# First version of a hand-synchronised raw Bass kernel for a two-branch graph layer (attention plus GCN, gated) with residual and layer norm, software-pipelined over 26 row tiles

A Trainium2 kernel in raw Bass, reviewed for correctness before it was run.

## The reference

~~~python
import numpy as np
import jax
import jax.numpy as jnp
def _softmax(x, axis=-1):
    return jax.nn.softmax(x, axis=axis)
def _gelu(x):
    return jax.nn.gelu(x, approximate=True)
def _silu(x):
    return jax.nn.silu(x)
def _sigmoid(x):
    return jax.nn.sigmoid(x)
def _layernorm(x, axis=-1, eps=1e-5):
    m = jnp.mean(x, axis=axis, keepdims=True)
    v = jnp.var(x, axis=axis, keepdims=True)
    return (x - m) / jnp.sqrt(v + eps)
def _scatter_add(tgt, idx, src, axis=0):
    return tgt.at[idx].add(src)
def _segment_sum(src, seg, n):
    return jax.ops.segment_sum(src, seg, n)
kernel_name = 'mk_adj_resnorm_d1_adj_512_d124f0'
def setup_inputs(seed: int = 0):
    np.random.seed(seed)
    _w = jnp.asarray
    def _rec_inputs():
        import jax
        import jax.numpy as jnp
        _gk = jax.random.key(seed)
        x = -0.0005963 + 1.001 * jax.random.normal(jax.random.fold_in(_gk, 1), (3327, 512), jnp.float32)
        _w = (1.0 + jnp.arange(3327, dtype=jnp.float32)) ** -0.5
        _w = _w / _w.mean()
        _pij = jnp.clip(0.00480914 * _w[:, None] * _w[None, :], 0.0, 1.0)
        _a = jax.random.uniform(jax.random.fold_in(_gk, 2), (3327, 3327)) < _pij
        _af = _a.astype(jnp.float32)
        adj = _af
        return x, adj
    x, adj = _rec_inputs()
    def _L0_gnn_setup():
        import jax, jax.numpy as jnp
        import numpy as np
        N = 6144
        D_IN = 512
        D_OUT = 512
        DENSITY = 0.005
        key = jax.random.key(seed)
        ks = jax.random.split(key, 12)
        x = jax.random.normal(ks[0], (N, D_IN), dtype=jnp.float32)
        adj_a = (jax.random.uniform(ks[1], (N, N)) < DENSITY).astype(jnp.float32)
        adj_b = (jax.random.uniform(ks[2], (N, N)) < DENSITY).astype(jnp.float32)
        W_sa = jax.random.normal(ks[3], (D_IN, D_OUT), dtype=jnp.float32) * (1.414 / np.sqrt(D_IN + D_OUT))
        a_sa = jax.random.normal(ks[4], (1, 2 * D_OUT), dtype=jnp.float32) * (1.414 / np.sqrt(1 + 2 * D_OUT))
        stdv = 1.0 / np.sqrt(D_OUT)
        W_gcnb = jax.random.uniform(ks[5], (D_IN, D_OUT), minval=-stdv, maxval=stdv, dtype=jnp.float32)
        b_gcnb = jax.random.uniform(ks[6], (D_OUT,), minval=-stdv, maxval=stdv, dtype=jnp.float32)
        s = 1.0 / np.sqrt(2 * D_IN)
        Wa = jax.random.uniform(ks[7], (1, 2 * D_IN), minval=-s, maxval=s, dtype=jnp.float32)
        ba = jax.random.uniform(ks[8], (1,), minval=-s, maxval=s, dtype=jnp.float32)
        Wb = jax.random.uniform(ks[9], (1, 2 * D_IN), minval=-s, maxval=s, dtype=jnp.float32)
        bb = jax.random.uniform(ks[10], (1,), minval=-s, maxval=s, dtype=jnp.float32)
        return {'x': x, 'adj_a': adj_a, 'adj_b': adj_b, 'W_sa': W_sa, 'a_sa': a_sa, 'W_gcnb': W_gcnb, 'b_gcnb': b_gcnb, 'Wa': Wa, 'ba': ba, 'Wb': Wb, 'bb': bb}
    _L0_gnn_all = _L0_gnn_setup()
    _L0_gnn_in = {k: v for k, v in _L0_gnn_all.items() if k in ('W_sa', 'a_sa', 'W_gcnb', 'b_gcnb', 'Wa', 'ba', 'Wb', 'bb', )}
    del _L0_gnn_all
    return {
        "x": x,
        "adj": adj,
        "L0_gnn_W_sa": _L0_gnn_in["W_sa"],
        "L0_gnn_a_sa": _L0_gnn_in["a_sa"],
        "L0_gnn_W_gcnb": _L0_gnn_in["W_gcnb"],
        "L0_gnn_b_gcnb": _L0_gnn_in["b_gcnb"],
        "L0_gnn_Wa": _L0_gnn_in["Wa"],
        "L0_gnn_ba": _L0_gnn_in["ba"],
        "L0_gnn_Wb": _L0_gnn_in["Wb"],
        "L0_gnn_bb": _L0_gnn_in["bb"],
    }
def reference(x, adj, L0_gnn_W_sa, L0_gnn_a_sa, L0_gnn_W_gcnb, L0_gnn_b_gcnb, L0_gnn_Wa, L0_gnn_ba, L0_gnn_Wb, L0_gnn_bb):
    import jax
    import jax.numpy as jnp
    def _L0_gnn_ref(x, adj_a, adj_b, W_sa, a_sa, W_gcnb, b_gcnb, Wa, ba, Wb, bb):
        import jax, jax.numpy as jnp
        import numpy as np
        N = 6144
        D_IN = 512
        D_OUT = 512
        DENSITY = 0.005
        type_sum_a = adj_a @ x
        type_sum_b = adj_b @ x
        attn_a = jax.nn.sigmoid(jnp.concatenate([type_sum_a, x], axis=1) @ Wa.T + ba)
        attn_b = jax.nn.sigmoid(jnp.concatenate([type_sum_b, x], axis=1) @ Wb.T + bb)
        h = x @ W_sa
        Hd = h.shape[1]
        s_left = h @ a_sa[0, :Hd]
        s_right = h @ a_sa[0, Hd:]
        scores = s_left[:, None] + s_right[None, :]
        e = jnp.where(adj_a != 0, jnp.exp(-jax.nn.leaky_relu(scores, 0.01)), 0.0)
        attn = e / (jnp.sum(e, axis=1, keepdims=True) + 1e-05)
        x_a = attn @ h
        x_b = adj_b @ (x @ W_gcnb) + b_gcnb
        return jax.nn.sigmoid(attn_a * x_a + attn_b * x_b)
    x = _layernorm(x + _L0_gnn_ref(x, adj, adj, L0_gnn_W_sa, L0_gnn_a_sa, L0_gnn_W_gcnb, L0_gnn_b_gcnb, L0_gnn_Wa, L0_gnn_ba, L0_gnn_Wb, L0_gnn_bb), axis=-1)
    return x
_drawn_inputs = setup_inputs
def setup_inputs(seed=0):
    import zlib
    import numpy as np
    out = dict(_drawn_inputs(seed))
    spreads = {}
    factors = {'L0_gnn_a_sa': 3.283, 'L0_gnn_b_gcnb': 21.63, 'L0_gnn_Wa': 3.196}
    for name, (base, spread) in spreads.items():
        noise = np.random.default_rng([zlib.crc32(name.encode()), seed]).standard_normal(out[name].shape)
        drawn = base * np.exp(spread * noise) if base else spread * noise
        out[name] = jnp.asarray(drawn.astype(out[name].dtype))
    for name, factor in factors.items():
        out[name] = (out[name] * factor).astype(out[name].dtype)
    return out
~~~

## The kernel

A first version; none has passed the check yet.

The kernel keeps x and both weight matrices in SBUF as float32r hi/lo pairs and streams the transposed adjacency in six chunks per row tile. It aggregates x before projecting, so attention and GCN share one projection of the scaled sums. Scores are split as exp(-0.01·l) · exp(-0.99·relu(l+r) - 0.01·r), with the row factor applied after aggregation. Row tiles are pipelined across the five engines: tile t aggregates while t-1 is gated and projected, t-2 is normalised and stored, and the row terms of t+1 are prepared, with parity-indexed buffers and explicit semaphores.

~~~python
from contextlib import ExitStack
import concourse.bass as bass
from concourse import mybir
ALU = mybir.AluOpType
ACT = mybir.ActivationFunctionType
AX_X = mybir.AxisListType.X
F32 = mybir.dt.float32
F32R = mybir.dt.float32r
BF16 = mybir.dt.bfloat16
P = 128
SLOPE = 0.01
EPS_ATTN = 1e-5
EPS_NORM = 1e-5
RING = 3
E_RING = 2
STAGES = 4
def chunks_of(tiles):
    sizes = [5, 4, 4, 5, 4, 4]
    assert sum(sizes) == tiles and len(sizes) % RING == 0 and len(sizes) % E_RING == 0
    return [(sum(sizes[:c]), n) for c, n in enumerate(sizes)]
def adj_resnorm_kernel(nc, x, adj_t, w_sa, a_sa, w_gcnb, b_gcnb, wa, ba, wb, bb, out):
    TILES, _, D = x.shape
    KT = D // P
    CHUNKS = chunks_of(TILES)
    NC = len(CHUNKS)
    LAST = TILES - 1
    NST = KT + TILES + KT
    assert TILES % 2 == 0
    with ExitStack() as ctx:
        def sb(name, shape, dt=F32):
            return ctx.enter_context(nc.sbuf_tensor(name, shape, dt))
        def psum(name, shape):
            return ctx.enter_context(nc.psum_tensor(name, shape, F32))
        def sem(name):
            return ctx.enter_context(nc.semaphore(name))
        x_hi = sb("x_hi", [P, TILES, D], F32R)
        x_lo = sb("x_lo", [P, TILES, D], F32R)
        w_hi = sb("w_hi", [P, 2, KT, D], F32R)
        w_lo = sb("w_lo", [P, 2, KT, D], F32R)
        width = [CHUNKS[s][1] for s in range(RING)]
        adj = [sb(f"adj{s}", [P, width[s], P]) for s in range(RING)]
        adj_r = [sb(f"adj_r{s}", [P, width[s], P], F32R) for s in range(RING)]
        e_hi = [sb(f"e_hi{s}", [P, width[s], P], F32R) for s in range(RING)]
        e_lo = [sb(f"e_lo{s}", [P, width[s], P], F32R) for s in range(RING)]
        e_raw = [sb(f"e_raw{s}", [P, max(width), P]) for s in range(E_RING)]
        esum = sb("esum", [P, 2, NC, P])
        zt_hi = sb("zt_hi", [P, 2, D], F32R)
        zt_lo = sb("zt_lo", [P, 2, D], F32R)
        work = sb("work", [P, STAGES, D])
        stage = [work[:, n, :] for n in range(STAGES)]
        zs = work[:, 0:2, :]
        y = [work[:, 2, :], work[:, 3, :]]
        x_row = sb("x_row", [P, D])
        product = sb("product", [P, D], BF16)
        a_row = [x_row[:, :], sb("a_right", [P, D])[:, :]]
        v_l = sb("v_l", [P, D])
        v_r = a_row[1]
        w_gate = sb("w_gate", [P, 2, 2, D])
        bias_row = v_r
        ident = sb("ident", [P, P])
        ones = sb("ones", [P, P])
        diag = sb("diag", [P, P])
        l_row = sb("l_row", [P, 2, P])
        r_col = sb("r_col", [P, TILES])
        r_neg = sb("r_neg", [P, TILES])
        v_col = sb("v_col", [P, 2, KT])
        gate_bias = sb("gate_bias", [P, 2])
        l_col = sb("l_col", [P, 2])
        gate_x = sb("gate_x", [P, 2, 2])
        gate_z = sb("gate_z", [P, 2])
        denom = sb("denom", [P, 2, 4])
        inverse = sb("inverse", [P, 2, 4])
        row_w = sb("row_w", [P, 2])
        alpha = sb("alpha", [P, 2])
        stats = sb("stats", [P, 6])
        moments = sb("moments", [P, 2, 2])
        var_eps = sb("var_eps", [P, 1])
        half = sb("half", [P, 1])
        newton = sb("newton", [P, 4])
        rstd = sb("rstd", [P, 2])
        z1 = [psum(f"z1_{n}", [P, D]) for n in range(2)]
        z2 = [psum(f"z2_{n}", [P, D]) for n in range(2)]
        zt = [psum(f"zt_{n}", [P, D]) for n in range(2)]
        proj = psum("proj", [P, D])
        misc = psum("misc", [P, D])
        l_psum = misc[:, 0:P]
        den_psum = misc[:, P:P + 1]
        staged = [sem(f"staged{n}") for n in range(STAGES)]
        vectors = sem("vectors")
        a_loaded = sem("a_loaded")
        bias_loaded = sem("bias_loaded")
        adj_loaded = [sem(f"adj_loaded{s}") for s in range(RING)]
        stored = [sem(f"stored{n}") for n in range(2)]
        ident_zero, ident_ready = sem("ident_zero"), sem("ident_ready")
        ones_ready = sem("ones_ready")
        v_dots, v_spread, v_ready = sem("v_dots"), sem("v_spread"), sem("v_ready")
        w_hi_ready, w_lo_ready = sem("w_hi_ready"), sem("w_lo_ready")
        x_hi_ready, r_dot, r_ready, x_lo_ready = sem("x_hi_ready"), sem("r_dot"), sem("r_ready"), sem("x_lo_ready")
        bias_neg = sem("bias_neg")
        row_joined, row_dots, diag_ready = sem("row_joined"), sem("row_dots"), sem("diag_ready")
        l_spread, l_ready = sem("l_spread"), sem("l_ready")
        relu_done, exp_done, adj_r_ready = sem("relu_done"), sem("exp_done"), sem("adj_r_ready")
        masked, e_hi_ready, e_lo_ready, esum_ready = sem("masked"), sem("e_hi_ready"), sem("e_lo_ready"), sem("esum_ready")
        chunk_used, den_ready = sem("chunk_used"), sem("den_ready")
        z_dots, gate_exp = sem("z_dots"), sem("gate_exp")
        denoms, inverses, alpha_ready, zs_ready = sem("denoms"), sem("inverses"), sem("alpha_ready"), sem("zs_ready")
        zt_ready, zt_hi_ready, zt_lo_ready = sem("zt_ready"), sem("zt_hi_ready"), sem("zt_lo_ready")
        proj_ready, u_ready, tanh_ready = sem("proj_ready"), sem("u_ready"), sem("tanh_ready")
        y_steps, moments_ready = sem("y_steps"), sem("moments_ready")
        half_ready, rstd_steps, rstd_ready, y_ready = sem("half_ready"), sem("rstd_steps"), sem("rstd_ready"), sem("y_ready")
        block = ctx.enter_context(nc.Block())
        def since(eng, s, value):
            if not isinstance(value, int) or value > 0:
                eng.wait_ge(s, value)
        def wait_apart(eng, s, value):
            eng.wait_ge(s, value)
            eng.wait_ge(ident_ready, 1)
        def for_tiles(eng, tile):
            tile(0, 0)
            tile(1, 1)
            with eng.Fori(1, TILES // 2 - 1) as pair:
                tile(pair * 2, 0)
                tile(pair * 2 + 1, 1)
            tile(LAST - 1, 0)
            tile(LAST, 1)
        def first(t):
            return isinstance(t, int) and t == 0
        def last(t):
            return isinstance(t, int) and t == LAST
        def has_older(t):
            return not isinstance(t, int) or t >= 2
        def x_rows(t):
            if isinstance(t, int):
                return x_hi[:, t, :].bitcast(F32), x_lo[:, t, :].bitcast(F32)
            return tuple(v[:, bass.ds(t, 1), :].rearrange("p o d -> p (o d)").bitcast(F32) for v in (x_hi, x_lo))
        @block.sync
        def _(sp):
            def load_stage(n):
                before = n - STAGES
                if 0 <= before < KT:
                    sp.wait_ge(v_dots, 2 * (before + 1))
                    sp.wait_ge(w_lo_ready, before + 1)
                elif before >= KT:
                    sp.wait_ge(x_lo_ready, before - KT + 1)
                if n < KT:
                    rows = w_sa[n]
                elif n < KT + TILES:
                    rows = x[n - KT]
                else:
                    rows = w_gcnb[n - KT - TILES]
                sp.dma_start(stage[n % STAGES], rows).then_inc(staged[n % STAGES], 16)
            def load_adj(t, c):
                j, n = CHUNKS[c]
                since(sp, masked, t * NC + (c - RING + 1))
                since(sp, adj_r_ready, t * NC + (c - RING + 1))
                sp.dma_start(adj[c % RING][:, :, :], adj_t[t, :, j:j + n, :]).then_inc(adj_loaded[c % RING], 16)
            def store(t, parity):
                sp.wait_ge(y_ready, t + 1)
                sp.dma_start(out[t], y[parity]).then_inc(stored[parity], 16)
            for n in range(KT):
                load_stage(n)
            for n in range(2):
                sp.dma_start(a_row[n], a_sa[:, n * D:(n + 1) * D].to_broadcast([P, D])).then_inc(a_loaded, 16)
            for n, w in enumerate((wa, wb)):
                sp.dma_start(w_gate[:, n, :, :].rearrange("p h d -> p (h d)"),
                             w.to_broadcast([P, 2 * D])).then_inc(vectors, 16)
            for n, b in enumerate((ba, bb)):
                sp.dma_start(gate_bias[:, n:n + 1], b.to_broadcast([P, 1])).then_inc(vectors, 16)
            def tile(t, parity):
                for c, (j, n) in enumerate(CHUNKS):
                    if first(t):
                        for jt in range(j, j + n):
                            load_stage(KT + jt)
                    load_adj(t, c)
                if first(t):
                    for k in range(KT):
                        load_stage(KT + TILES + k)
                    sp.wait_ge(x_lo_ready, TILES)
                    sp.dma_start(bias_row, b_gcnb.to_broadcast([P, D])).then_inc(bias_loaded, 16)
                if has_older(t):
                    store(t - 2, parity)
            for_tiles(sp, tile)
            store(LAST - 1, 0)
            store(LAST, 1)
            for n in range(2):
                sp.wait_ge(stored[n], 16 * TILES // 2)
        @block.gpsimd
        def _(pool):
            nc.gpsimd.memset(ident[:, :], 0.0).then_inc(ident_zero, 1)
            pool.wait_ge(ident_zero, 1)
            nc.gpsimd.affine_select(out=ident[:, :], in_=ident[:, :], compare_op=ALU.not_equal, fill=1.0, base=0,
                                    pattern=[[-1, P]], channel_multiplier=1).then_inc(ident_ready, 1)
            nc.gpsimd.memset(ones[:, :], 1.0).then_inc(ones_ready, 1)
            nc.gpsimd.memset(half[:, :], -0.5).then_inc(half_ready, 1)
            def split_w(k, m):
                n = k if m == 0 else KT + TILES + k
                pool.wait_ge(staged[n % STAGES], 16 * (n // STAGES + 1))
                pool.wait_ge(w_hi_ready, m * KT + k + 1)
                nc.gpsimd.tensor_tensor(w_lo[:, m, k, :], stage[n % STAGES], w_hi[:, m, k, :].bitcast(F32),
                                        ALU.subtract).then_inc(w_lo_ready, 1)
            for m in range(2):
                for k in range(KT):
                    split_w(k, m)
            def rstd_of(t, parity):
                wait_apart(pool, moments_ready, t + 1)
                nc.gpsimd.tensor_scalar(var_eps[:, :], moments[:, parity, 1:2], EPS_NORM, None, ALU.add) \
                    .then_inc(rstd_steps, 1)
                pool.wait_ge(rstd_steps, t * 5 + 1)
                nc.gpsimd.tensor_tensor(newton[:, 0:1], var_eps[:, :], half[:, :], ALU.pow).then_inc(rstd_steps, 1)
                pool.wait_ge(rstd_steps, t * 5 + 2)
                nc.gpsimd.tensor_tensor(newton[:, 1:2], newton[:, 0:1], newton[:, 0:1], ALU.mult) \
                    .then_inc(rstd_steps, 1)
                pool.wait_ge(rstd_steps, t * 5 + 3)
                nc.gpsimd.tensor_tensor(newton[:, 2:3], newton[:, 1:2], var_eps[:, :], ALU.mult) \
                    .then_inc(rstd_steps, 1)
                wait_apart(pool, rstd_steps, t * 5 + 4)
                nc.gpsimd.tensor_scalar(newton[:, 3:4], newton[:, 2:3], -0.5, 1.5, ALU.mult, ALU.add) \
                    .then_inc(rstd_steps, 1)
                pool.wait_ge(rstd_steps, t * 5 + 5)
                nc.gpsimd.tensor_tensor(rstd[:, parity:parity + 1], newton[:, 3:4], newton[:, 0:1], ALU.mult) \
                    .then_inc(rstd_ready, 1)
            for_tiles(pool, rstd_of)
        @block.scalar
        def _(act):
            def w_part(k, m):
                n = k if m == 0 else KT + TILES + k
                act.wait_ge(staged[n % STAGES], 16 * (n // STAGES + 1))
                nc.scalar.copy(w_hi[:, m, k, :], stage[n % STAGES]).then_inc(w_hi_ready, 1)
            def x_part(jt):
                n = KT + jt
                act.wait_ge(staged[n % STAGES], 16 * (n // STAGES + 1))
                nc.scalar.copy(x_hi[:, jt, :], stage[n % STAGES]).then_inc(x_hi_ready, 1)
            def weights(t, parity, c):
                j, n = CHUNKS[c]
                e = e_raw[c % E_RING]
                if c == 0:
                    act.wait_ge(l_ready, t + 1)
                if first(t):
                    act.wait_ge(r_ready, 2 * (c + 1))
                since(act, esum_ready, t * NC + (c - E_RING + 1))
                for k in range(n):
                    ins = nc.scalar.activation(e[:, k, :], l_row[:, parity, :], ACT.Relu,
                                                bias=r_col[:, j + k:j + k + 1])
                ins.then_inc(relu_done, 1)
                act.wait_ge(relu_done, t * NC + (c + 1))
                for k in range(n):
                    ins = nc.scalar.activation(e[:, k, :], e[:, k, :], ACT.Exp, scale=SLOPE - 1.0,
                                                bias=r_neg[:, j + k:j + k + 1])
                ins.then_inc(exp_done, 1)
            def adjacency(t, c):
                act.wait_ge(adj_loaded[c % RING], (t * (NC // RING) + (c // RING + 1)) * 16)
                since(act, chunk_used, t * NC + (c - RING + 1))
                nc.scalar.copy(adj_r[c % RING][:, :, :], adj[c % RING][:, :, :]).then_inc(adj_r_ready, 1)
            def gate_exps(t, parity):
                act.wait_ge(z_dots, t * 2 + 2)
                for g in range(2):
                    nc.scalar.activation(denom[:, parity, g:g + 1], gate_z[:, g:g + 1], ACT.Exp, scale=-1.0,
                                         bias=gate_x[:, parity, g:g + 1])
                nc.scalar.activation(row_w[:, parity:parity + 1], l_col[:, parity:parity + 1], ACT.Exp,
                                     scale=-SLOPE).then_inc(gate_exp, 1)
            def zt_part(t):
                act.wait_ge(zt_ready, t + 1)
                since(act, proj_ready, t)
                for h in range(2):
                    ins = nc.scalar.copy(zt_hi[:, h, :], zt[h][:, :])
                ins.then_inc(zt_hi_ready, 1)
            def tanh_half(t, parity):
                act.wait_ge(u_ready, t + 1)
                nc.scalar.activation(y[parity], y[parity], ACT.Tanh, scale=0.5).then_inc(tanh_ready, 1)
            for k in range(KT):
                w_part(k, 0)
            def tile(t, parity):
                for c, (j, n) in enumerate(CHUNKS):
                    if first(t):
                        for jt in range(j, j + n):
                            x_part(jt)
                    weights(t, parity, c)
                    adjacency(t, c)
                    if c == 3 and not first(t):
                        gate_exps(t - 1, 1 - parity)
                        if has_older(t):
                            tanh_half(t - 2, parity)
                    if c == 5 and not first(t):
                        zt_part(t - 1)
                if first(t):
                    for k in range(KT):
                        w_part(k, 1)
            for_tiles(act, tile)
            gate_exps(LAST, 1)
            tanh_half(LAST - 1, 0)
            zt_part(LAST)
            tanh_half(LAST, 1)
        @block.tensor
        def _(pe):
            def spread_v():
                pe.wait_ge(ones_ready, 1)
                for h in range(2):
                    for k in range(KT):
                        pe.wait_ge(diag_ready, h * KT + k + 1)
                        nc.tensor.matmul(zt[h][:, k * P:(k + 1) * P], ones[:, :], diag[:, :], start=True,
                                         stop=True).then_inc(v_spread, 1)
            def spread_l(t):
                pe.wait_ge(diag_ready, t + (2 * KT + 1))
                nc.tensor.matmul(l_psum, ones[:, :], diag[:, :], start=True, stop=True).then_inc(l_spread, 1)
            def chunk(t, parity, c):
                j, n = CHUNKS[c]
                s = c % RING
                pe.wait_ge(adj_r_ready, t * NC + (c + 1))
                pe.wait_ge(e_lo_ready, t * NC + (c + 1))
                if first(t):
                    pe.wait_ge(x_lo_ready, j + n)
                if c == 0:
                    since(pe, zs_ready, t - 1)
                for k in range(n):
                    jt = j + k
                    begin, end = jt == 0, jt == TILES - 1
                    nc.tensor.matmul(z2[parity][:, :], adj_r[s][:, k, :], x_hi[:, jt, :], start=begin, stop=False)
                    nc.tensor.matmul(z2[parity][:, :], adj_r[s][:, k, :], x_lo[:, jt, :], start=False, stop=end)
                    nc.tensor.matmul(z1[parity][:, :], e_hi[s][:, k, :], x_hi[:, jt, :], start=begin, stop=False)
                    nc.tensor.matmul(z1[parity][:, :], e_hi[s][:, k, :], x_lo[:, jt, :], start=False, stop=False)
                    ins = nc.tensor.matmul(z1[parity][:, :], e_lo[s][:, k, :], x_hi[:, jt, :], start=False, stop=end)
                ins.then_inc(chunk_used, 1)
            def denominator(t, parity):
                pe.wait_ge(esum_ready, t * NC + NC)
                pe.wait_ge(l_ready, TILES if last(t) else t + 2)
                since(pe, denoms, t)
                for c in range(NC):
                    ins = nc.tensor.matmul(den_psum, esum[:, parity, c, :], ones[:, 0:1], start=(c == 0),
                                            stop=(c == NC - 1))
                ins.then_inc(den_ready, 1)
            def turn(t):
                pe.wait_ge(zs_ready, t + 1)
                since(pe, zt_lo_ready, t)
                for h in range(2):
                    for k in range(KT):
                        ins = nc.tensor.transpose(zt[h][:, k * P:(k + 1) * P], zs[:, h, k * P:(k + 1) * P],
                                                   ident[:, :])
                ins.then_inc(zt_ready, 1)
            def project(t):
                pe.wait_ge(zt_lo_ready, t + 1)
                if first(t):
                    pe.wait_ge(w_lo_ready, 2 * KT)
                since(pe, u_ready, t)
                steps = [(h, k, a, b) for h in range(2) for k in range(KT)
                         for a, b in ((zt_hi, w_hi), (zt_hi, w_lo), (zt_lo, w_hi))]
                for n, (h, k, a, b) in enumerate(steps):
                    ins = nc.tensor.matmul(proj[:, :], a[:, h, k * P:(k + 1) * P], b[:, h, k, :], start=(n == 0),
                                            stop=(n == len(steps) - 1))
                ins.then_inc(proj_ready, 1)
            spread_v()
            spread_l(0)
            def tile(t, parity):
                for c in range(NC):
                    chunk(t, parity, c)
                    if c == 0 and not last(t):
                        since(pe, denoms, t - 1)
                        spread_l(t + 1)
                    if c == 2 and not first(t):
                        turn(t - 1)
                    if c == 4 and not first(t):
                        project(t - 1)
                denominator(t, parity)
            for_tiles(pe, tile)
            turn(LAST)
            project(LAST)
        @block.vector
        def _(dve):
            def dot(in0, in1, scale, start, accum, done, count):
                since(dve, done, count)
                nc.vector.tensor_tensor_reduce(product[:, :], in0, in1, scale, start, ALU.mult, ALU.add,
                                               accum).then_inc(done, 1)
            dve.wait_ge(a_loaded, 32)
            for k in range(KT):
                dve.wait_ge(staged[k], 16)
                for h in range(2):
                    dot(stage[k], a_row[h], 1.0, 0.0, v_col[:, h, k:k + 1], v_dots, 2 * k + h)
            dve.wait_ge(ident_ready, 1)
            dve.wait_ge(v_dots, 2 * KT)
            for h in range(2):
                for k in range(KT):
                    since(dve, v_spread, h * KT + k)
                    nc.vector.tensor_scalar(diag[:, :], ident[:, :], v_col[:, h, k:k + 1], None, ALU.mult) \
                        .then_inc(diag_ready, 1)
            dve.wait_ge(v_spread, 2 * KT)
            nc.vector.tensor_copy(v_l[:, :], zt[0][:, :]).then_inc(v_ready, 1)
            nc.vector.tensor_copy(v_r, zt[1][:, :]).then_inc(v_ready, 1)
            dve.wait_ge(vectors, 16 * 4)
            nc.vector.tensor_scalar(gate_bias[:, :], gate_bias[:, :], -1.0, None, ALU.mult).then_inc(bias_neg, 1)
            dve.wait_ge(v_ready, 2)
            dve.wait_ge(bias_neg, 1)
            def sources(c):
                j, n = CHUNKS[c]
                for jt in range(j, j + n):
                    item = KT + jt
                    dve.wait_ge(staged[item % STAGES], 16 * (item // STAGES + 1))
                    dot(stage[item % STAGES], v_r, 1.0, 0.0, r_col[:, jt:jt + 1], r_dot, jt)
                    dve.wait_ge(x_hi_ready, jt + 1)
                    nc.vector.tensor_tensor(x_lo[:, jt, :], stage[item % STAGES], x_hi[:, jt, :].bitcast(F32),
                                            ALU.subtract).then_inc(x_lo_ready, 1)
                dve.wait_ge(r_dot, j + n)
                nc.vector.tensor_scalar(r_neg[:, j:j + n], r_col[:, j:j + n], -SLOPE, None, ALU.mult) \
                    .then_inc(r_ready, 2)
            def target(t, parity):
                hi, lo = x_rows(t)
                nc.vector.tensor_tensor(x_row[:, :], hi, lo, ALU.add).then_inc(row_joined, 1)
                dve.wait_ge(row_joined, t + 1)
                dot(x_row[:, :], v_l[:, :], 1.0, 0.0, l_col[:, parity:parity + 1], row_dots, t * 3)
                for g in range(2):
                    dot(x_row[:, :], w_gate[:, g, 1, :], -1.0, gate_bias[:, g:g + 1], gate_x[:, parity, g:g + 1],
                        row_dots, t * 3 + (g + 1))
                since(dve, l_spread, t)
                dve.wait_ge(row_dots, t * 3 + 3)
                nc.vector.tensor_scalar(diag[:, :], ident[:, :], l_col[:, parity:parity + 1], None, ALU.mult) \
                    .then_inc(diag_ready, 1)
            def l_copy(t, parity):
                dve.wait_ge(l_spread, t + 1)
                nc.vector.tensor_copy(l_row[:, parity, :], l_psum).then_inc(l_ready, 1)
            def parts(t, parity, c):
                n = CHUNKS[c][1]
                s = c % RING
                e = e_raw[c % E_RING][:, 0:n, :]
                count = t * NC + (c + 1)
                dve.wait_ge(exp_done, count)
                dve.wait_ge(adj_loaded[s], (t * (NC // RING) + (c // RING + 1)) * 16)
                nc.vector.scalar_tensor_tensor(e, adj[s][:, :, :], 0.0, e, ALU.not_equal, ALU.mult) \
                    .then_inc(masked, 1)
                dve.wait_ge(masked, count)
                since(dve, chunk_used, t * NC + (c - RING + 1))
                nc.vector.tensor_copy(e_hi[s][:, :, :], e).then_inc(e_hi_ready, 1)
                dve.wait_ge(e_hi_ready, count)
                nc.vector.tensor_tensor(e_lo[s][:, :, :], e, e_hi[s][:, :, :].bitcast(F32), ALU.subtract) \
                    .then_inc(e_lo_ready, 1)
                if c == 0:
                    since(dve, den_ready, t - 1)
                nc.vector.tensor_reduce(esum[:, parity, c, :], e.rearrange("p j i -> p i j"), AX_X, ALU.add) \
                    .then_inc(esum_ready, 1)
            def gate_dots(t, parity):
                dve.wait_ge(chunk_used, t * NC + NC)
                for g in range(2):
                    dot(z2[parity][:, :], w_gate[:, g, 0, :], 1.0, 0.0, gate_z[:, g:g + 1], z_dots, t * 2 + g)
            def scale_sums(t, parity):
                dve.wait_ge(gate_exp, t + 1)
                nc.vector.tensor_scalar(denom[:, parity, 0:2], denom[:, parity, 0:2], 1.0, None, ALU.add)
                dve.wait_ge(den_ready, t + 1)
                nc.vector.tensor_scalar(denom[:, parity, 2:3], den_psum, row_w[:, parity:parity + 1], EPS_ATTN,
                                        ALU.mult, ALU.add).then_inc(denoms, 1)
                dve.wait_ge(denoms, t + 1)
                nc.vector.reciprocal(inverse[:, parity, 0:3], denom[:, parity, 0:3]).then_inc(inverses, 1)
                dve.wait_ge(inverses, t + 1)
                nc.vector.scalar_tensor_tensor(alpha[:, parity:parity + 1], inverse[:, parity, 0:1],
                                               row_w[:, parity:parity + 1], inverse[:, parity, 2:3], ALU.mult,
                                               ALU.mult).then_inc(alpha_ready, 1)
                if first(t):
                    dve.wait_ge(w_lo_ready, 2 * KT)
                    dve.wait_ge(bias_loaded, 16)
                since(dve, zt_ready, t)
                nc.vector.tensor_scalar(zs[:, 1, :], z2[parity][:, :], inverse[:, parity, 1:2], None, ALU.mult)
                dve.wait_ge(alpha_ready, t + 1)
                nc.vector.tensor_scalar(zs[:, 0, :], z1[parity][:, :], alpha[:, parity:parity + 1], None, ALU.mult) \
                    .then_inc(zs_ready, 1)
            def zt_rest(t):
                dve.wait_ge(zt_hi_ready, t + 1)
                since(dve, proj_ready, t)
                for h in range(2):
                    ins = nc.vector.tensor_tensor(zt_lo[:, h, :], zt[h][:, :], zt_hi[:, h, :].bitcast(F32),
                                                   ALU.subtract)
                ins.then_inc(zt_lo_ready, 1)
            def add_bias(t, parity):
                dve.wait_ge(proj_ready, t + 1)
                if has_older(t):
                    dve.wait_ge(stored[parity], (t - parity) * 8)
                nc.vector.scalar_tensor_tensor(y[parity], bias_row, inverse[:, parity, 1:2], proj[:, :],
                                               ALU.mult, ALU.add).then_inc(u_ready, 1)
            def residual(t, parity):
                hi, lo = x_rows(t)
                dve.wait_ge(tanh_ready, t + 1)
                nc.vector.scalar_tensor_tensor(y[parity], y[parity], 0.5, lo, ALU.mult, ALU.add).then_inc(y_steps, 1)
                dve.wait_ge(y_steps, t * 3 + 1)
                nc.vector.scalar_tensor_tensor(y[parity], y[parity], 0.5, hi, ALU.add, ALU.add).then_inc(y_steps, 1)
                dve.wait_ge(y_steps, t * 3 + 2)
                nc.vector.bn_stats(stats[:, :], y[parity]).then_inc(y_steps, 1)
                wait_apart(dve, y_steps, t * 3 + 3)
                nc.vector.bn_aggr(moments[:, parity, :], stats[:, :]).then_inc(moments_ready, 1)
            def normalise(t, parity):
                dve.wait_ge(rstd_ready, t + 1)
                nc.vector.tensor_scalar(y[parity], y[parity], moments[:, parity, 0:1], rstd[:, parity:parity + 1],
                                        ALU.subtract, ALU.mult).then_inc(y_ready, 1)
            def tile(t, parity):
                for c in range(NC):
                    if first(t):
                        sources(c)
                        if c == 0:
                            dve.wait_ge(x_lo_ready, CHUNKS[0][1])
                            target(0, 0)
                            l_copy(0, 0)
                    parts(t, parity, c)
                    if c == 0 and not last(t):
                        target(t + 1, 1 - parity)
                    if c == 2:
                        if has_older(t):
                            add_bias(t - 2, parity)
                        if not first(t):
                            gate_dots(t - 1, 1 - parity)
                    if c == 3:
                        if not last(t):
                            l_copy(t + 1, 1 - parity)
                        if not first(t):
                            scale_sums(t - 1, 1 - parity)
                    if c == 4 and has_older(t):
                        residual(t - 2, parity)
                    if c == 5:
                        if not first(t):
                            zt_rest(t - 1)
                        if has_older(t):
                            normalise(t - 2, parity)
            for_tiles(dve, tile)
            add_bias(LAST - 1, 0)
            gate_dots(LAST, 1)
            scale_sums(LAST, 1)
            residual(LAST - 1, 0)
            zt_rest(LAST)
            normalise(LAST - 1, 0)
            add_bias(LAST, 1)
            residual(LAST, 1)
            normalise(LAST, 1)
def kernel(x, adj, L0_gnn_W_sa, L0_gnn_a_sa, L0_gnn_W_gcnb, L0_gnn_b_gcnb, L0_gnn_Wa, L0_gnn_ba, L0_gnn_Wb,
           L0_gnn_bb):
    import numpy as np
    import concourse.bacc as bacc
    from concourse.bass_utils import run_bass_kernel_spmd
    x = np.asarray(x)
    adj = np.asarray(adj)
    nodes, d = x.shape
    tiles = -(-nodes // P)
    x_pad = np.zeros((tiles * P, d), x.dtype)
    x_pad[:nodes] = x
    adj_pad = np.zeros((tiles * P, tiles * P), adj.dtype)
    adj_pad[:nodes, :nodes] = adj
    adj_t = adj_pad.reshape(tiles, P, tiles, P).transpose(0, 3, 2, 1)
    arrays = {
        "x": x_pad.reshape(tiles, P, d),
        "adj_t": adj_t,
        "w_sa": np.asarray(L0_gnn_W_sa).reshape(d // P, P, d),
        "a_sa": np.asarray(L0_gnn_a_sa),
        "w_gcnb": np.asarray(L0_gnn_W_gcnb).reshape(d // P, P, d),
        "b_gcnb": np.asarray(L0_gnn_b_gcnb).reshape(1, d),
        "wa": np.asarray(L0_gnn_Wa),
        "ba": np.asarray(L0_gnn_ba).reshape(1, 1),
        "wb": np.asarray(L0_gnn_Wb),
        "bb": np.asarray(L0_gnn_bb).reshape(1, 1),
    }
    arrays = {f"{name}_dram": np.ascontiguousarray(a) for name, a in arrays.items()}
    nc = bacc.Bacc("TRN2", target_bir_lowering=False, num_devices=1)
    args = [nc.dram_tensor(name, a.shape, mybir.dt.from_np(a.dtype), kind="ExternalInput").ap()
            for name, a in arrays.items()]
    out = nc.dram_tensor("out_dram", (tiles, P, d), F32, kind="ExternalOutput").ap()
    adj_resnorm_kernel(nc, *args, out)
    r = run_bass_kernel_spmd(nc, [arrays], core_ids=[0])
    return np.asarray(r.results[0]["out_dram"]).reshape(tiles * P, d)[:nodes]
~~~

## The check

The check is the build for the chip, then a run in the instruction-level simulator with its race detector on. The run must end, and the outputs must be finite and agree with the reference within bounds. The ways it can end:

A. it passes
B. a data race: two accesses to the same memory (SBUF, PSUM or DRAM) that nothing orders, a PSUM bank conflict among them
C. a semaphore race: a wait that different increments can meet, or an increment or clear that is not ordered with a wait and can change what the wait sees
D. deadlock or hang: instructions wait on each other for ever, whether the build finds the cycle, the simulator stops, or the run times out
E. NaN or inf turns up in an output or on the way
F. wrong values: finite, but they differ from the reference by more than the check allows
G. a read of memory that was never written or still holds another tile's data, or an access out of bounds
H. the build refuses the kernel: no space, an operand or instruction that the hardware rules do not allow, or a check of the builder such as low-precision accumulation
I. the chip stops the program with an error

## The review, before the run

**Space.** The large SBUF buffers through `l_row` total 211,456 bytes per partition. The small columns bring this to about 212,000, against about 208 KiB usable (224 KiB less the 16 KiB scratch, per the Trainium skill's SBUF page). It fits, narrowly. PSUM uses exactly eight banks: z1×2, z2×2, zt×2, proj and misc.

**Staging.** `load_stage` refills a slot only after `w_lo_ready`/`v_dots` or `x_lo_ready`. Wait values match the load counts: n=32 on slot 0 is the ninth load, 144. `zs` and `y` alias the stages, and `scale_sums(0)` waits for `w_lo_ready, 2 * KT`. Safe.

**Chunk rings.** With g = 6t+c, `adj` refills after `masked` and `adj_r_ready` reach g-2. `e_hi`, `e_lo` and `adj_r` wait for `chunk_used` g-2, and `e_raw` waits for `esum_ready` g-1. All are correct for rings of three and two, and the widths 5,4,4 repeat.

**PSUM.** z banks are reused after `zs_ready >= t-1`. In misc, `spread_l(t+1)` precedes `l_copy(t+1)`, which precedes the DVE read of `den_psum`. `denominator(t)` waits for `l_ready >= t+2` (`TILES` for the last tile) and `denoms >= t`. The turn, zt_part, zt_rest, project chain is ordered. No bank collision found.

**Deadlock.** `turn(t-1)` after PE chunk 2 needs DVE chunk 3, which needs only PE chunk 0 and the `spread_l(t+1)` after it. `project(t-1)` after chunk 4 needs DVE chunk 5, which needs only PE chunk 2 and the `turn(t-1)` after it. The tail closes: `stored[1] >= 192` is twelve stores. No cycle found.

**Semaphores.** Each DMA semaphore has one load in flight or is awaited at its total (`vectors` 64, `a_loaded` 32). `half_ready` is never awaited, but Pool's later `rstd_steps` wait follows that memset in the same queue.

**Parity buffers across the pipeline.** `inverse`, `denom`, `moments`, `rstd`, `l_row` and `esum` each have their last reader before the writer two tiles later. `gate_x` and `l_col` do not.

DVE tile t runs `target(t + 1, 1 - parity)` at c == 0. This writes `gate_x[:, parity, g:g + 1]` and `l_col[:, parity:parity + 1]` in slot 1-parity.

At c == 2 of the same DVE tile, `gate_dots(t - 1, 1 - parity)` raises `z_dots` to 2t. Only then can ACT's `gate_exps(t - 1, 1 - parity)` pass `act.wait_ge(z_dots, t * 2 + 2)`. It then reads `bias=gate_x[:, parity, g:g + 1]` from slot 1-parity.

With t=1, `target(2, 0)` fills slot 0 first, and `gate_exps(0, 0)` then reads slot 0. Tile 0 is therefore gated with the x·w term of rows 256–383. The lifetime spans three tiles (t-1, t, t+1) and the buffer has two slots.

Tiles 0 to 23 all use the term of tile+2. Only 24 and 25 are right, because no later target overwrites them. Semaphores order every access, so a race detector has nothing to report.

**Size of the error.** The stale `l_col` changes `row_w`, which cancels between numerator and denominator except for the 1e-5 epsilon. The stale `gate_x` does not cancel. Wa is uniform within ±0.1, so x·Wa_right has a standard deviation near 1.3; Wb gives about 0.4. Swapping rows moves the logits by about 1.8 and 0.6, and the gates by roughly 0.1 or more. The GCN branch is of order 2, so normalised outputs move by a few hundredths typically and by tenths at worst. That far exceeds the hi/lo arithmetic error.

**Numerics otherwise.** Scores have a standard deviation of a few units, so exp stays finite and masking by zero is safe. `e_raw`, `denom` and `stats` are written before they are read. The padded row gives a nonzero variance. The bf16 `product` is only the discarded elementwise output; the accumulators are fp32.

Least trust: the two-slot `gate_x` written by `target` one tile ahead and read by `gate_exps` one tile behind.

A 4%, B 6%, C 2%, D 4%, E 1%, F 74%, G 2%, H 6%, I 1%.
Forecast: F.

## The result

The version gave wrong values.

~~~text
output 0 (3327, 512): relative error 3.776e-02 (under 2e-2 is asked for); farthest at (2162, 329): -0.3338850140571594 for 0.0775836780667305
~~~

## The repair

A later version passed the same check. Against the failing version:

~~~diff
--- before.py
+++ after.py
@@ -65,19 +65,17 @@
         r_neg = sb("r_neg", [P, TILES])
         v_col = sb("v_col", [P, 2, KT])
         gate_bias = sb("gate_bias", [P, 2])
-        l_col = sb("l_col", [P, 2])
-        gate_x = sb("gate_x", [P, 2, 2])
+        row_cols = sb("row_cols", [P, 2, 3])
+        held_cols = sb("held_cols", [P, 3])
         gate_z = sb("gate_z", [P, 2])
         denom = sb("denom", [P, 2, 4])
         inverse = sb("inverse", [P, 2, 4])
         row_w = sb("row_w", [P, 2])
         alpha = sb("alpha", [P, 2])
-        stats = sb("stats", [P, 6])
-        moments = sb("moments", [P, 2, 2])
-        var_eps = sb("var_eps", [P, 1])
-        half = sb("half", [P, 1])
-        newton = sb("newton", [P, 4])
-        rstd = sb("rstd", [P, 2])
+        stats = sb("stats", [P, 2, 6])
+        factor = sb("factor", [P, 8])
+        scratch = sb("scratch", [P, 16])
+        norm = sb("norm", [P, 2, 2])
         z1 = [psum(f"z1_{n}", [P, D]) for n in range(2)]
         z2 = [psum(f"z2_{n}", [P, D]) for n in range(2)]
         zt = [psum(f"zt_{n}", [P, D]) for n in range(2)]
@@ -97,6 +95,7 @@
         w_hi_ready, w_lo_ready = sem("w_hi_ready"), sem("w_lo_ready")
         x_hi_ready, r_dot, r_ready, x_lo_ready = sem("x_hi_ready"), sem("r_dot"), sem("r_ready"), sem("x_lo_ready")
         bias_neg = sem("bias_neg")
+        cols_held = sem("cols_held")
         row_joined, row_dots, diag_ready = sem("row_joined"), sem("row_dots"), sem("diag_ready")
         l_spread, l_ready = sem("l_spread"), sem("l_ready")
         relu_done, exp_done, adj_r_ready = sem("relu_done"), sem("exp_done"), sem("adj_r_ready")
@@ -106,15 +105,13 @@
         denoms, inverses, alpha_ready, zs_ready = sem("denoms"), sem("inverses"), sem("alpha_ready"), sem("zs_ready")
         zt_ready, zt_hi_ready, zt_lo_ready = sem("zt_ready"), sem("zt_hi_ready"), sem("zt_lo_ready")
         proj_ready, u_ready, tanh_ready = sem("proj_ready"), sem("u_ready"), sem("tanh_ready")
-        y_steps, moments_ready = sem("y_steps"), sem("moments_ready")
-        half_ready, rstd_steps, rstd_ready, y_ready = sem("half_ready"), sem("rstd_steps"), sem("rstd_ready"), sem("y_ready")
+        y_steps, stats_ready = sem("y_steps"), sem("stats_ready")
+        factor_ready, moment_steps, norm_ready, y_ready = (sem(n) for n in ("factor_ready", "moment_steps",
+                                                                            "norm_ready", "y_ready"))
         block = ctx.enter_context(nc.Block())
         def since(eng, s, value):
             if not isinstance(value, int) or value > 0:
                 eng.wait_ge(s, value)
-        def wait_apart(eng, s, value):
-            eng.wait_ge(s, value)
-            eng.wait_ge(ident_ready, 1)
         def for_tiles(eng, tile):
             tile(0, 0)
             tile(1, 1)
@@ -191,7 +188,9 @@
             nc.gpsimd.affine_select(out=ident[:, :], in_=ident[:, :], compare_op=ALU.not_equal, fill=1.0, base=0,
                                     pattern=[[-1, P]], channel_multiplier=1).then_inc(ident_ready, 1)
             nc.gpsimd.memset(ones[:, :], 1.0).then_inc(ones_ready, 1)
-            nc.gpsimd.memset(half[:, :], -0.5).then_inc(half_ready, 1)
+            for n, value in enumerate((0.5, 1.0 / D, 0.25, EPS_NORM, -0.5, 1.5, 1.0)):
+                nc.gpsimd.memset(factor[:, n:n + 1], value).then_inc(factor_ready, 1)
+            pool.wait_ge(factor_ready, 7)
             def split_w(k, m):
                 n = k if m == 0 else KT + TILES + k
                 pool.wait_ge(staged[n % STAGES], 16 * (n // STAGES + 1))
@@ -201,25 +200,31 @@
             for m in range(2):
                 for k in range(KT):
                     split_w(k, m)
-            def rstd_of(t, parity):
-                wait_apart(pool, moments_ready, t + 1)
-                nc.gpsimd.tensor_scalar(var_eps[:, :], moments[:, parity, 1:2], EPS_NORM, None, ALU.add) \
-                    .then_inc(rstd_steps, 1)
-                pool.wait_ge(rstd_steps, t * 5 + 1)
-                nc.gpsimd.tensor_tensor(newton[:, 0:1], var_eps[:, :], half[:, :], ALU.pow).then_inc(rstd_steps, 1)
-                pool.wait_ge(rstd_steps, t * 5 + 2)
-                nc.gpsimd.tensor_tensor(newton[:, 1:2], newton[:, 0:1], newton[:, 0:1], ALU.mult) \
-                    .then_inc(rstd_steps, 1)
-                pool.wait_ge(rstd_steps, t * 5 + 3)
-                nc.gpsimd.tensor_tensor(newton[:, 2:3], newton[:, 1:2], var_eps[:, :], ALU.mult) \
-                    .then_inc(rstd_steps, 1)
-                wait_apart(pool, rstd_steps, t * 5 + 4)
-                nc.gpsimd.tensor_scalar(newton[:, 3:4], newton[:, 2:3], -0.5, 1.5, ALU.mult, ALU.add) \
-                    .then_inc(rstd_steps, 1)
-                pool.wait_ge(rstd_steps, t * 5 + 5)
-                nc.gpsimd.tensor_tensor(rstd[:, parity:parity + 1], newton[:, 3:4], newton[:, 0:1], ALU.mult) \
-                    .then_inc(rstd_ready, 1)
-            for_tiles(pool, rstd_of)
+            def moments(t, parity):
+                s, m = stats[:, parity, :], scratch
+                pool.wait_ge(stats_ready, t + 1)
+                steps = [
+                    (m[:, 0:2], s[:, 1:3], s[:, 4:6], ALU.add),
+                    (m[:, 2:3], s[:, 1:2], s[:, 4:5], ALU.subtract),
+                    (m[:, 3:4], m[:, 2:3], m[:, 2:3], ALU.mult),
+                    (m[:, 4:6], m[:, 0:2], factor[:, 0:2], ALU.mult),
+                    (m[:, 6:7], m[:, 3:4], factor[:, 2:3], ALU.mult),
+                    (m[:, 7:8], m[:, 5:6], m[:, 6:7], ALU.add),
+                    (m[:, 8:9], m[:, 7:8], factor[:, 3:4], ALU.add),
+                    (m[:, 9:10], m[:, 8:9], factor[:, 4:5], ALU.pow),
+                    (m[:, 10:11], m[:, 9:10], m[:, 9:10], ALU.mult),
+                    (m[:, 11:12], m[:, 10:11], m[:, 8:9], ALU.mult),
+                    (m[:, 12:13], m[:, 11:12], factor[:, 4:5], ALU.mult),
+                    (m[:, 13:14], m[:, 12:13], factor[:, 5:6], ALU.add),
+                    (norm[:, parity, 1:2], m[:, 13:14], m[:, 9:10], ALU.mult),
+                    (norm[:, parity, 0:1], m[:, 4:5], factor[:, 6:7], ALU.mult),
+                ]
+                for n, (dst, a, b, op) in enumerate(steps):
+                    if n:
+                        pool.wait_ge(moment_steps, t * (len(steps) - 1) + n)
+                    ins = nc.gpsimd.tensor_tensor(dst, a, b, op)
+                    ins.then_inc(moment_steps if n < len(steps) - 1 else norm_ready, 1)
+            for_tiles(pool, moments)
         @block.scalar
         def _(act):
             def w_part(k, m):
@@ -253,10 +258,11 @@
                 nc.scalar.copy(adj_r[c % RING][:, :, :], adj[c % RING][:, :, :]).then_inc(adj_r_ready, 1)
             def gate_exps(t, parity):
                 act.wait_ge(z_dots, t * 2 + 2)
+                act.wait_ge(cols_held, t + 1)
                 for g in range(2):
                     nc.scalar.activation(denom[:, parity, g:g + 1], gate_z[:, g:g + 1], ACT.Exp, scale=-1.0,
-                                         bias=gate_x[:, parity, g:g + 1])
-                nc.scalar.activation(row_w[:, parity:parity + 1], l_col[:, parity:parity + 1], ACT.Exp,
+                                         bias=held_cols[:, g:g + 1])
+                nc.scalar.activation(row_w[:, parity:parity + 1], held_cols[:, 2:3], ACT.Exp,
                                      scale=-SLOPE).then_inc(gate_exp, 1)
             def zt_part(t):
                 act.wait_ge(zt_ready, t + 1)
@@ -404,14 +410,16 @@
                 hi, lo = x_rows(t)
                 nc.vector.tensor_tensor(x_row[:, :], hi, lo, ALU.add).then_inc(row_joined, 1)
                 dve.wait_ge(row_joined, t + 1)
-                dot(x_row[:, :], v_l[:, :], 1.0, 0.0, l_col[:, parity:parity + 1], row_dots, t * 3)
+                dot(x_row[:, :], v_l[:, :], 1.0, 0.0, row_cols[:, parity, 2:3], row_dots, t * 3)
                 for g in range(2):
-                    dot(x_row[:, :], w_gate[:, g, 1, :], -1.0, gate_bias[:, g:g + 1], gate_x[:, parity, g:g + 1],
+                    dot(x_row[:, :], w_gate[:, g, 1, :], -1.0, gate_bias[:, g:g + 1], row_cols[:, parity, g:g + 1],
                         row_dots, t * 3 + (g + 1))
                 since(dve, l_spread, t)
                 dve.wait_ge(row_dots, t * 3 + 3)
-                nc.vector.tensor_scalar(diag[:, :], ident[:, :], l_col[:, parity:parity + 1], None, ALU.mult) \
+                nc.vector.tensor_scalar(diag[:, :], ident[:, :], row_cols[:, parity, 2:3], None, ALU.mult) \
                     .then_inc(diag_ready, 1)
+            def hold_cols(t, parity):
+                nc.vector.tensor_copy(held_cols[:, :], row_cols[:, parity, :]).then_inc(cols_held, 1)
             def l_copy(t, parity):
                 dve.wait_ge(l_spread, t + 1)
                 nc.vector.tensor_copy(l_row[:, parity, :], l_psum).then_inc(l_ready, 1)
@@ -475,15 +483,13 @@
                 hi, lo = x_rows(t)
                 dve.wait_ge(tanh_ready, t + 1)
                 nc.vector.scalar_tensor_tensor(y[parity], y[parity], 0.5, lo, ALU.mult, ALU.add).then_inc(y_steps, 1)
-                dve.wait_ge(y_steps, t * 3 + 1)
+                dve.wait_ge(y_steps, t * 2 + 1)
                 nc.vector.scalar_tensor_tensor(y[parity], y[parity], 0.5, hi, ALU.add, ALU.add).then_inc(y_steps, 1)
-                dve.wait_ge(y_steps, t * 3 + 2)
-                nc.vector.bn_stats(stats[:, :], y[parity]).then_inc(y_steps, 1)
-                wait_apart(dve, y_steps, t * 3 + 3)
-                nc.vector.bn_aggr(moments[:, parity, :], stats[:, :]).then_inc(moments_ready, 1)
+                dve.wait_ge(y_steps, t * 2 + 2)
+                nc.vector.bn_stats(stats[:, parity, :], y[parity]).then_inc(stats_ready, 1)
             def normalise(t, parity):
-                dve.wait_ge(rstd_ready, t + 1)
-                nc.vector.tensor_scalar(y[parity], y[parity], moments[:, parity, 0:1], rstd[:, parity:parity + 1],
+                dve.wait_ge(norm_ready, t + 1)
+                nc.vector.tensor_scalar(y[parity], y[parity], norm[:, parity, 0:1], norm[:, parity, 1:2],
                                         ALU.subtract, ALU.mult).then_inc(y_ready, 1)
             def tile(t, parity):
                 for c in range(NC):
@@ -494,7 +500,11 @@
                             target(0, 0)
                             l_copy(0, 0)
                     parts(t, parity, c)
+                    if c == 0 and not first(t):
+                        hold_cols(t - 1, 1 - parity)
                     if c == 0 and not last(t):
+                        if not first(t):
+                            dve.wait_ge(cols_held, t)
                         target(t + 1, 1 - parity)
                     if c == 2:
                         if has_older(t):
@@ -515,6 +525,7 @@
                             normalise(t - 2, parity)
             for_tiles(dve, tile)
             add_bias(LAST - 1, 0)
+            hold_cols(LAST, 1)
             gate_dots(LAST, 1)
             scale_sums(LAST, 1)
             residual(LAST - 1, 0)
~~~

## Why

**The fault.** The gate terms of a row tile live in `gate_x = sb("gate_x", [P, 2, 2])` and its attention score term in `l_col = sb("l_col", [P, 2])`. Both have one slot per parity. A tile's values must last across three tiles of the DVE program: `target` writes them one tile ahead, and `gate_exps` reads them one tile behind.

Take DVE tile t=1, with parity 1.

1. At `c == 0` it runs `target(t + 1, 1 - parity)`, that is `target(2, 0)`. This writes the x-part of tile 2's gate logits into slot 0 of `gate_x`, and tile 2's score into slot 0 of `l_col`. Slot 0 still held tile 0's values, which nothing had read for the gates.
2. At `c == 2` it runs `gate_dots(t - 1, 1 - parity)`, that is `gate_dots(0, 0)`. Its two dots raise `z_dots` to 2.
3. Only now can ACT pass `act.wait_ge(z_dots, t * 2 + 2)` for tile 0. It reads `bias=gate_x[:, parity, g:g + 1]` from slot 0 and finds tile 2's term.

The same order holds in every later DVE tile up to 24, where `target(25, 1)` overwrites tile 23's slot. Tiles 0 to 23 are therefore gated with the x-term of tile+2. Tiles 24 and 25 keep their own values because no later target exists.

**How this fits the message.** Row 2162 is row 114 of tile 16, because 16 × 128 = 2048. DVE tile 17 runs `target(18, 0)` before `gate_dots(16, 0)`, so that row was gated with the term of row 2418. The gate multiplies a whole branch before the sigmoid and the layer norm. The result is finite, and the farthest element is off by about 0.41. The stale `l_col` enters `row_w`, which stands in both `alpha` and its denominator and cancels apart from `EPS_ATTN`. The visible damage thus comes through `gate_x`. Semaphores and program order put the overwrite before the read, so there is no race to report.

**What removes it.** `row_cols` merges the two buffers and keeps two slots. The new step is `hold_cols(t - 1, 1 - parity)`, which copies the older tile's three columns into `held_cols`. `dve.wait_ge(cols_held, t)` then holds back `target(t + 1, 1 - parity)` until the copy is done. ACT waits with `act.wait_ge(cols_held, t + 1)` and reads `held_cols`.

One copy is enough. `scale_sums` waits for `gate_exp` at `c == 3`, before the next DVE tile overwrites `held_cols`. `hold_cols(LAST, 1)` serves the tail. This is a cure: the right tile's values now reach the gate.

**What has nothing to do with it.** The move from `bn_aggr` and `tensor_scalar` to a chain of Pool `tensor_tensor` steps is written to compute the same mean, variance and reciprocal root by another route. Its `factor`, `scratch`, `norm`, `stats_ready` and `norm_ready`, the two-slot `stats`, the new `y_steps` counts and the removal of `wait_apart` all belong to that move. The second wait in `wait_apart`, on `ident_ready`, carried no data.

**What is not settled.** The repair changes both areas at once, and no run separates them. That the gate lines alone would pass is not run. The old moments path shows no arithmetic fault on reading, while the slot reuse is certain from the code. The message does not define its relative error, so the exact 3.776e-02 was not derived.

## On a chip

By the code, yes: a chip would use the same wrong gate terms, and the ordered overwrite by itself raises no error. The `row_dots` wait inside `target`, the DVE's program order and ACT's wait on `z_dots` put the overwrite before the read on any machine that keeps the semaphores. This rests on the kernel's code; no chip run is shown.

## The review in hindsight

The review named the cause, the affected tiles and the letter. The deciding step was to stop at the parity buffers and compare each one's last reader with the writer two tiles later. That isolated "`gate_x` and `l_col` do not".

It then placed `target(2, 0)` before `gate_exps(0, 0)` with t=1 and counted the lifetime: "three tiles (t-1, t, t+1) and the buffer has two slots". It also saw why a race detector stays silent, because every access is ordered.

Its size estimate, "a few hundredths typically and by tenths at worst", fits a farthest difference of about 0.41 and is of the order of the reported relative error of 3.776e-02, which the message does not define. It separated the stale `l_col`, which cancels apart from the epsilon, from the stale `gate_x`, which does not. The farthest row lies in tile 16, inside its range of 0 to 23.

## What to carry to other kernels

In a software pipeline with parity-indexed buffers, write down for each buffer the stage that writes it and the stage of its last read, and count the tiles between them. A buffer written one tile ahead and read one tile behind, with the write first in each step, outlives two slots. Look for a third slot, a copy taken before the slot is refilled, or a refill moved after the last read, and check the waits that guard each slot and the copy itself. Fully ordered accesses do not prove the right data: an overwrite that always precedes the read gives wrong values and nothing for a race detector to report.
